# A change to a kernel

A Trainium2 kernel in raw Bass. Each change is traced through the code before it is run; then its result is given, and at the end why.

## The inputs

The reference program's inputs, by name, type and shape:

~~~text
L0_attn_a_X: float32 [8, 256, 128]
L0_attn_a_Wq: float32 [128, 256]
L0_attn_a_Wk: float32 [128, 256]
L0_attn_a_Wv: float32 [128, 256]
L0_attn_a_Wo: float32 [256, 128]
L0_attn_a_lambda_q1: float32 [16, 8]
L0_attn_a_lambda_k1: float32 [16, 8]
L0_attn_a_lambda_q2: float32 [16, 8]
L0_attn_a_lambda_k2: float32 [16, 8]
L0_attn_a_rms_scale: float32 [16]
L0_attn_b_Wq: float32 [128, 128]
L0_attn_b_Wk: float32 [128, 128]
L0_attn_b_Wv: float32 [128, 128]
L0_attn_b_Wo: float32 [128, 128]
L0_ffn_fc1_A: float32 [32, 128, 64]
L0_ffn_fc1_B: float32 [32, 64, 512]
L0_ffn_fc2_A: float32 [32, 512, 64]
L0_ffn_fc2_B: float32 [32, 64, 128]
L0_ffn_fc1_logits: float32 [32]
L0_ffn_fc2_logits: float32 [32]
~~~

## The kernel

This version passes the check below. Parts that the changes do not touch are left out, as marked.

~~~python
from contextlib import ExitStack
import numpy as np
import concourse.bass as bass
from concourse import mybir
F32 = mybir.dt.float32
BF16 = mybir.dt.bfloat16
I32 = mybir.dt.int32
ALU = mybir.AluOpType
ACT = mybir.ActivationFunctionType
AX = mybir.AxisListType.X
P = 128
SEQS, SEQ, D = 8, 256, 128
TILES = SEQS * SEQ // P
FIRST = 1
TPS = SEQ // P
HEADS, DH = 16, 8
DV = 2 * DH
ROOT_OF_INV_DV = 0.25
MAPS = 2 * HEADS
F = 512
FCH = F // P
PRIMS, R = 32, 64
KR = PRIMS * R // P
# ... lines 24 to 39 left out
HMAPS = GMAPS // 2
GROUPS = SEQS * MAPS // GMAPS
UMAPS = 4
UNITS = SEQS * MAPS // UMAPS
UPG = GMAPS // UMAPS
UPS = MAPS // UMAPS
SLOTS = 16
BANKS_U = 3
PROBS = 4
PARTS = 3
L_SHIFT, L_EXP, L_PV, L_OT, L_VAUG = 4, 6, 8, 9, 5
L_DEN, L_DIFF, L_SQ, L_MS, L_ROOT, L_NORM, L_OPT, L_OPROJ, L_STAT = 16, 17, 19, 19, 20, 21, 22, 23, 23
def live(index, count):
    return not isinstance(index, int) or 0 <= index < count
def past(value):
    return not isinstance(value, int) or value > 0
def hybrid_kernel(nc, X, Wq, Wk, Wv, Wo, lq1, lk1, lq2, lk2, rms_scale, bWq, bWk, bWv, bWo,
# ... lines 57 to 59 left out
    parts_dram = nc.dram_tensor("qk_parts", (SEQS, 2, COMPS + 1, P, SEQ), BF16, kind="Internal").ap()
    with ExitStack() as ctx:
# ... lines 62 to 65 left out
        ps = ctx.enter_context(nc.psum_tensor("ps", [P, 8, 512], F32))
        xs = sb("xs", [P, TILES, D])
        moments = sb("moments", [P, TILES, 2])
# ... lines 69 to 71 left out
        rstd = sb("rstd", [P, TILES])
# ... lines 73 to 75 left out
        ident = sb("ident", [P, P])
# ... lines 77 to 92 left out
        lam = sb("lam", [P, HEADS])
# ... lines 94 to 100 left out
        w1 = sb("w1", [P, F])
# ... lines 102 to 105 left out
        qk_parts = sb("qk_parts_sb", [P, PARTS, 2, COMPS, SEQ], BF16)
        qk_rest = sb("qk_rest", [P, 2, 2, 512])
        a1T = sb("a1T", [P, KR, P])
# ... lines 109 to 111 left out
        def carve(at, shape, dt=F32, parts=P):
            n = int(np.prod(shape))
            words = n if dt == F32 else n // 2
            ap = arena[0:parts, at:at + words]
            if dt != F32:
                ap = ap.bitcast(dt)
            names = "abcdef"[:len(shape)]
            if len(shape) > 1:
                ap = ap.rearrange(f"p ({' '.join(names)}) -> p {' '.join(names)}",
                                  **{k: s for k, s in zip(names[1:], shape[1:])})
            return ap, at + words
        a1, at = carve(0, (PRIMS * R,))
        b1, at = carve(at, (KR, F))
        a2, at = carve(at, (FCH, PRIMS, R))
        b2, at = carve(at, (KR, D))
        vaug, at = carve(0, (2, TPS, HEADS, DV + 1))
        rowmax, at = carve(at, (2, TPS, GMAPS))
        shift, at = carve(at, (2, SHIFT_ROWS, SEQ), BF16, GMAPS)
        probs, at = carve(at, (PROBS, BANKS_U, 512))
        ot_sb, at = carve(at, (2, SEQ))
        o_sb, at = carve(at, (2, TPS, MAPS, DV + 1))
        rden, at = carve(at, (TPS, MAPS))
        rden2, at = carve(at, (TPS, HEADS))
        o1, at = carve(at, (TPS, HEADS, DV))
        o2, at = carve(at, (TPS, HEADS, DV))
        o_n, at = carve(at, (TPS, HEADS, DV))
# ... lines 138 to 143 stand in the diff
            return ap.rearrange("p (h t) -> p h t", h=2)
        def stack_rows(slot, side, half, n):
            return stacks[TILE_ROWS * half:TILE_ROWS * half + n, slot, side]
        junk_columns = iter(range(16))
        def load_log_exp(act):
            nc.scalar.preload_act_table_set("natural_log_exp_and_others")
        def load_table(act, function):
            column = next(junk_columns)
            nc.scalar.activation(junk[:, column:column + 1], eps[:], function)
# ... lines 153 to 181 left out
        parts_out = [sem(f"parts_out{i}") for i in range(PARTS)]
# ... lines 183 to 195 left out
        acc_done = sem("acc_done")
        w12_done = sem("w12_done")
        def load_stack(eng, g, slot):
            half = slot % 2
            seq = g // 2
            row = GMAPS * SEQ
            whole = parts_dram[seq, half]
            for w, (q_at, k_at) in enumerate(WINDOWS):
                for h in range(2):
                    src = bass.AP(whole.tensor, whole.offset + q_at * P * SEQ + h * HMAPS * SEQ,
# ... lines 206 to 226 left out
        FGROUPS = 4 + KR
        X_BANK, PROJ_BANKS, ACC_BANK, FT_BANK = 0, (1, 2, 3, 7), 4, 5
        FACTORS = (((0, 1), ()), ((2,), (0,)), ((3,), (1,)), ((), (2,)), ((), (3,)), ((4, 5), ()),
# ... lines 230 to 264 left out
        def factors_tensor(pe, slot):
            def factor_transposes(i):
# ... lines 267 to 272 left out
                for j in range(4):
                    if i < 4:
                        c = 4 * i + j
                        src = a1[:, c * P:(c + 1) * P]
                    else:
                        src = a2[:, j, 2 * (i - 4):2 * (i - 3)].rearrange("p k r -> p (k r)")
# ... lines 279 to 298 left out
            ahead, behind = FACTORS[slot]
# ... lines 300 to 429 left out
        def project_vector(dve):
# ... lines 431 to 499 left out
            for b in range(SEQS):
# ... lines 501 to 511 left out
                if b == 4:
                    dve.wait_ge(acc_done, 4)
                    nc.vector.tensor_copy(w1[:], ps[:, ACC_BANK, :]).then_inc(w12_done, 1)
# ... lines 515 to 563 left out
        scoredT = sem("scoredT")
        exp_done = sem("exp_done")
        masked = sem("masked")
        pv_done = sem("pv_done")
        ot_copied = sem("ot_copied")
        ott_done = sem("ott_done")
        o_copied = sem("o_copied")
        rden_done = sem("rden_done")
        post = sem("post")
        sq_done = sem("sq_done")
        ms_raw = sem("ms_raw")
        ms_log = sem("ms_log")
        normed = sem("normed")
        nT_done = sem("nT_done")
        oT_done = sem("oT_done")
        oproj_done = sem("oproj_done")
        resid_done = sem("resid_done")
        st2_done = sem("st2_done")
# ... lines 582 to 588 stand in the diff
                for j in range(SLOTS):
                    emit(it, j)
                    if it == 0 and j <= HEAD_SLOTS:
                        head(j)
            for j in range(L_STAT - UPS + 1):
                amid(j)
# ... lines 595 to 600 stand in the diff
            return (SLOTS // UPS) * it + (j - lag) // UPS
        def shifts_before(it, j):
            return (SLOTS // UPG) * it + (j - L_SHIFT - 1) // UPG + 1
        def attend_sync(sp):
            sp.wait_ge(parts_out[1], 48)
# ... lines 606 to 616 left out
            for b in range(SEQS - PARTS, SEQS):
                sp.wait_ge(parts_out[b % PARTS], 48 * (b // PARTS + 1))
            for it in range(GROUPS // 4 - 1):
                for k in range(4):
                    g = 4 * it + k
                    store_shift(g + 1, (k + 1) % 4)
                    sp.wait_ge(scoredT, BANKS_U * UPG * (g + 1))
                    load_stack(sp, g + 4, k)
            for g in range(GROUPS - 4, GROUPS - 1):
                store_shift(g + 1, (g + 1) % 4)
# ... lines 627 to 633 stand in the diff
                        mrms.unsqueeze(2).to_broadcast([P, TPS * HEADS, DV]),
                        op=ALU.mult).then_inc(normed, 1)
            for started in (post, normed):
                pool.sem_inc(started, FIRST)
            def emit(it, j):
                n = unit(it, j, L_EXP)
                if live(n, UNITS):
                    r = (j - L_EXP) % PROBS
                    for s in range(BANKS_U):
                        pool.wait_ge(exp_done, BANKS_U * n + s + 1)
# ... lines 644 to 646 left out
                        else:
                            diag = probs[:, r, s, :].rearrange("p (m q) -> p m q", m=UMAPS)
                        nc.gpsimd.affine_select(out=diag, in_=diag, compare_op=ALU.is_ge, fill=0.0, base=0,
                                                pattern=[[0, 2 if s < 2 else UMAPS], [1, P]],
                                                channel_multiplier=-1).then_inc(masked, 1)
                        if s == 1:
                            normalise(it, j)
# ... lines 654 to 660 stand in the diff
                    pool.wait_ge(rden_done, b + 1)
                    if past(b):
                        pool.wait_ge(post, FIRST + 4 * b)
                        pool.wait_ge(normed, FIRST + b)
                    nc.gpsimd.tensor_tensor(rden2, rden.rearrange("p t (h c) -> p t h c", c=2)[:, :, :, 1],
                                            lam[:].unsqueeze(1).to_broadcast([P, TPS, HEADS]),
                                            op=ALU.mult).then_inc(post, 1)
                    nc.gpsimd.tensor_tensor(o1.rearrange("p t h d -> p (t h) d"), num[:, :, 0, 0:DV],
# ... lines 669 to 675 stand in the diff
                    nc.gpsimd.tensor_tensor(
                        o2.rearrange("p t h d -> p (t h) d"), num[:, :, 1, 0:DV],
                        rden2.rearrange("p t h -> p (t h)").unsqueeze(2).to_broadcast([P, TPS * HEADS, DV]),
                        op=ALU.mult).then_inc(post, 1)
                    pool.wait_ge(post, FIRST + 4 * b + 3)
                    nc.gpsimd.tensor_tensor(o1, o1, o2, op=ALU.subtract).then_inc(post, 1)
            turns(pool, emit, amid, lambda slot: None)
        def attend_scalar(act, amid):
            def emit(it, j):
                n = unit(it, j, L_EXP)
                g = group(it, j, L_SHIFT)
                if live(n, UNITS):
                    r = (j - L_EXP) % PROBS
                    if past(n - PROBS + 1):
                        act.wait_ge(pv_done, n - PROBS + 1)
                    for s in range(BANKS_U):
                        act.wait_ge(scoredT, BANKS_U * n + s + 1)
# ... lines 693 to 699 left out
                            inverse_root(it, j)
                if not live(n, UNITS) and (j - L_SHIFT) % UPG == 0 and live(g, GROUPS):
                    shift_high(it, j)
                if not live(n, UNITS):
# ... lines 704 to 717 stand in the diff
                    if u == 0 and past(b - 1):
                        act.wait_ge(post, FIRST + 4 * (b - 1))
                    src = ps[:, M_BANK, 0:TPS * P].rearrange("p (t m d) -> p t m d", t=TPS, m=UMAPS)
                    nc.scalar.copy(o_sb[:, v, :, UMAPS * u:UMAPS * u + UMAPS, :],
                                   src[:, :, :, 0:DV + 1]).then_inc(o_copied, 1)
                columns(it, j)
                b = seq(it, j, L_VAUG)
                if (j - L_VAUG) % UPS == 0 and live(b, SEQS):
                    if past(b - 1):
                        act.wait_ge(pv_done, UPS * (b - 1))
                    nc.scalar.copy(vaug[:, (j - L_VAUG) // UPS % 2].rearrange("p t h d -> p t (h d)"),
                                   values[:, bass.ds(TPS * b, TPS), :, :].rearrange("p t h d -> p t (h d)"))\
# ... lines 730 to 736 stand in the diff
                    nc.scalar.activation(o_n.rearrange("p t h d -> p (t h d)"),
                                         o1.rearrange("p t h d -> p (t h d)"), ACT.Square,
                                         scale=ROOT_OF_INV_DV).then_inc(sq_done, 1)
            def inverse_root(it, j):
                b = seq(it, j, L_ROOT)
                if (j - L_ROOT) % UPS == 0 and live(b, SEQS):
                    act.wait_ge(ms_raw, FIRST + b + 1)
                    nc.scalar.activation(msum, msum, ACT.Ln, bias=eps[:, 0:1]).then_inc(ms_log, 1)
                    act.wait_ge(ms_log, b + 1)
                    if past(b):
                        act.wait_ge(normed, FIRST + b)
# ... lines 748 to 754 stand in the diff
            def shift_high(it, j):
                g, k = group(it, j, L_SHIFT), (j - L_SHIFT) // UPG
                act.wait_ge(maxT_done, g + 1)
                if past(g - 1):
                    for h in range(2):
                        act.wait_ge(shift_in[(k - 2) % 4][h], 32 * (it + (k - 2) // 4 + 1))
                nc.scalar.activation(shift[:, k % 2, 0, :], ps[0:GMAPS, M_BANK, 0:SEQ], ACT.Copy,
                                     scale=-1.0).then_inc(shift_hi, 1)
            def head(slot):
                if slot < HEAD_SLOTS:
                    scale_factors_scalar(act, SEQS + slot)
                if slot == HEAD_SLOTS - 1:
                    act.wait_ge(acc_done, FGROUPS)
                    nc.scalar.copy(w2[:].rearrange("p a b -> p (a b)"), ps[:, ACC_BANK, :]).then_inc(w12_done, 1)
            turns(act, emit, amid, head)
        def attend_vector(dve, amid):
            for started in (ms_raw, resid_done, mom2_done, root):
                dve.sem_inc(started, FIRST)
            def shift_low(it, j):
                g = group(it, j, L_SHIFT)
                if (j - L_SHIFT) % UPG == 0 and live(g, GROUPS):
                    k = (j - L_SHIFT) // UPG
                    dve.wait_ge(shift_hi, g + 1)
                    nc.vector.scalar_tensor_tensor(
                        out=shift[:, k % 2, 1, :], in0=ps[0:GMAPS, M_BANK, 0:SEQ], scalar=-1.0,
                        in1=shift[:, k % 2, 0, :], op0=ALU.mult, op1=ALU.subtract).then_inc(shift_lo, 1)
            def residual(it, j):
                b = seq(it, j, L_OPROJ)
                if (j - L_OPROJ) % UPS == 0 and live(b, SEQS):
                    dve.wait_ge(oproj_done, b + 1)
                    x2 = xs[:, bass.ds(2 * b, 2), :].rearrange("p t d -> p (t d)")
                    nc.vector.tensor_tensor(x2, ps[:, M_BANK, 0:TPS * D], x2, op=ALU.add)\
                        .then_inc(resid_done, 1)
            def mean_squares(it, j):
                b = seq(it, j, L_MS)
                if (j - L_MS) % UPS == 0 and live(b, SEQS):
                    dve.wait_ge(sq_done, b + 1)
                    if past(b):
# ... lines 793 to 798 stand in the diff
                    uu, gs = j % UPG, j // UPG % 2
                    dve.wait_ge(scored, BANKS_U * n + 1)
                    carry_wait(dve, tick_dve)
                    for m in range(UMAPS):
                        block = ps[:, S_BANK, m * P:(m + 1) * P]
                        at = UMAPS * uu + m
# ... lines 805 to 810 left out
                    dve.wait_ge(scored, BANKS_U * (n + 1))
                    nc.vector.tensor_reduce(
                        out=rowmax[:, gs, 1, UMAPS * uu:UMAPS * (uu + 1)],
                        in_=ps[:, S_BANK + 1:S_BANK + 3, :].rearrange("p b (m k) -> p (b m) k", m=2),
                        axis=AX, op=ALU.max).then_inc(maxed, 2)
# ... lines 816 to 822 stand in the diff
                    v = (j - L_DEN) // UPS % 2
                    dve.wait_ge(o_copied, UPS * (b + 1))
# ... lines 825 to 830 stand in the diff
                    token_moments(dve, tick_dve, TPS * b, TPS, st2_done, mom2_done, b, FIRST)
            def head(slot):
                if slot < HEAD_SLOTS:
                    scale_factors_vector(dve, SEQS + slot)
                if slot == HEAD_SLOTS:
                    scaled_wait(dve, FGROUPS - 1)
                    nc.vector.memset(ps[:, O_BANK:O_BANK + 2, 0:SEQ], 0.0).then_inc(cleared, 1)
            turns(dve, emit, amid, head)
        def attend_tensor(pe, amid):
            pe.sem_inc(nT_done, FIRST)
            def scores_wait(it, j, s):
                n = unit(it, j, 0)
                slot = j // UPG % 4
                if live(n, UNITS):
                    if s == 0 and j % UPG == 0:
                        pe.wait_ge(stack_in[slot], 16 * 2 * len(WINDOWS) * (it + 1))
                    if past(n):
                        pe.wait_ge(maxed, BANKS_U * (n - 1) + s + 1)
# ... lines 849 to 870 left out
            def shifted_wait(it, j, s):
                n = unit(it, j, L_EXP)
                jj = j - L_EXP
                if live(n, UNITS):
                    if s == 0 and jj % 2 == 0:
                        pe.wait_ge(shift_in[jj // UPG % 4][jj % UPG // 2], 32 * (it + jj // SLOTS + 1))
                    if past(BANKS_U * n + s - 1):
                        pe.wait_ge(exp_done, BANKS_U * n + s - 1)
                    if n == 0 and s == 1:
                        pe.wait_ge(w12_done, 2)
            def shifted(it, j, s, m):
# ... lines 882 to 887 left out
                if s < 2:
                    last = nc.tensor.matmul(bank[:, m * SEQ:(m + 1) * SEQ], k[:, m0 + 2 * s + m, 0:P],
                                            q[:, m0 + 2 * s + m, :], start=True, stop=True)
                    if m == 1:
                        last.then_inc(scoredT, 1)
                else:
                    last = nc.tensor.matmul(bank[:, m * P:(m + 1) * P], k[:, m0 + m, P:SEQ],
                                            q[:, m0 + m, P:SEQ], start=True, stop=True)
                    if m == UMAPS - 1:
                        last.then_inc(scoredT, 1)
# ... lines 898 to 911 left out
            def weigh_values(it, j, t):
# ... lines 913 to 933 left out
                if t == 1:
                    last.then_inc(pv_done, 1)
            def emit(it, j):
# ... lines 937 to 941 left out
                if (j - L_SHIFT) % UPG == 0 and live(g, GROUPS):
                    k = (j - L_SHIFT) // UPG
                    pe.wait_ge(maxed, BANKS_U * UPG * (g + 1))
# ... lines 945 to 956 left out
                if live(n, UNITS):
# ... lines 958 to 960 left out
                    if (j - L_OPT - 1) % UPS == 0 and live(b, SEQS):
                        pe.wait_ge(oT_done, b + 1)
                    b = seq(it, j, L_OPROJ)
                    if (j - L_OPROJ) % UPS == 0 and live(b, SEQS):
                        pe.wait_ge(resid_done, FIRST + b + 1)
                    pe.wait_ge(ot_copied, n + 1)
                    if past(n):
                        pe.wait_ge(o_copied, n)
# ... lines 969 to 971 left out
                    last.then_inc(ott_done, 1)
                b = seq(it, j, L_OPT)
                if (j - L_OPT) % UPS == 0 and live(b, SEQS):
                    pe.wait_ge(normed, FIRST + b + 1)
                    transposes_copied(it, j + 1)
                    if past(b):
                        pe.wait_ge(resid_done, FIRST + b)
# ... lines 979 to 983 left out
                    last.then_inc(nT_done, 1)
            def transposes_copied(it, j):
                n = unit(it, j, L_OT)
                n = min(n, UNITS) if isinstance(n, int) else n
                if past(n):
                    pe.wait_ge(o_copied, n)
            def output_projection(it, j):
                b = seq(it, j, L_OPROJ)
                if (j - L_OPROJ) % UPS == 0 and live(b, SEQS):
                    pe.wait_ge(oT_done, b + 1)
                    transposes_copied(it, j)
                    for t in range(TPS):
                        for c in range(2):
                            last = nc.tensor.matmul(ps[:, M_BANK, t * D:(t + 1) * D], oT[:, t, c, :],
                                                    wo[:, c, :], start=(c == 0), stop=(c == 1))
                    last.then_inc(oproj_done, 1)
            def head(slot):
                if slot < HEAD_SLOTS:
                    factors_tensor(pe, SEQS + slot)
            turns(pe, emit, amid, head)
# ... lines 1004 to 1017 stand in the diff
                nc.scalar.activation(log_var[:, c], moments[:, c, 1], ACT.Ln, bias=eps[:, 0:1]).then_inc(S["log"], 1)
        def block_rstd(act, S, *blocks):
            for k in blocks:
                c = slice(BT * k, BT * k + BT)
                act.wait_ge(S["log"], k + 1)
                nc.scalar.activation(rstd[:, c], log_var[:, c], ACT.Exp, scale=-0.5).then_inc(S["rstd"], 1)
        def block_shift(dve, S, *blocks):
            for k in blocks:
                c = slice(BT * k, BT * k + BT)
                dve.wait_ge(S["rstd"], k + 1)
                nc.vector.scalar_tensor_tensor(out=shift_ln[:, c], in0=moments[:, c, 0], scalar=-1.0,
                                               in1=rstd[:, c], op0=ALU.mult, op1=ALU.mult).then_inc(S["ln"], 1)
# ... lines 1030 to 1032 left out
        def feed_rows_scalar(act, S, k):
            act.wait_ge(S["ln"], k + 1)
            if k >= 2:
                act.wait_ge(S["xT"], k - 1)
            for t in range(BT):
                last = normed_rows(act, f_xn[:, k % 2, t, :], BT * k + t)
            last.then_inc(S["xn"], 1)
        def feed_columns_scalar(act, S, k):
# ... lines 1041 to 1074 stand in the diff
            if k >= 2:
# ... lines 1076 to 1082 stand in the diff
        def feed_store_sync(sp):
            for k in range(TILES // BT):
                sp.wait_ge(F2["res"], k + 1)
                sp.dma_start(out_tiles[:, BT * k:BT * k + BT, :], xs[:, BT * k:BT * k + BT, :])\
                  .then_inc(F2["stored"], 16)
# ... lines 1088 to 1101 stand in the diff
        oT_l, at = carve(at, (2, TPS * P))
        names = ("log rstd ln xn xT xnT qkv neg exp phi v kv pre prod nd inv oraw o oT oTs out res st mom").split()
        L = {k: sem(f"l_{k}") for k in names}
        PROJ, SUM, BACK = 1, 2, 3
        def slots(eng, emit, amid):
# ... lines 1107 to 1116 left out
        def linear_gpsimd(pool, amid):
            pool.sem_inc(L["oraw"], FIRST)
            def emit(it, u):
                b, w = 2 * it + u - BACK, (u - BACK) % 2
                if live(b, SEQS):
                    pool.wait_ge(L["inv"], b + 1)
                    if past(b - 1):
                        pool.wait_ge(L["oT"], FIRST + b - 1)
# ... lines 1125 to 1129 left out
                    pool.wait_ge(L["oraw"], FIRST + b + 1)
# ... lines 1131 to 1134 left out
                if live(b, SEQS):
                    for t in range(TPS):
                        pool.wait_ge(L["phi"], TPS * b + t + 1)
# ... lines 1138 to 1142 left out
                        nc.gpsimd.tensor_tensor(
# ... lines 1144 to 1146 left out
                            .then_inc(L["kv"], 1)
                        nc.gpsimd.tensor_copy(kv[:, w, t, DH, :], phi[:, w, t, D:2 * D])\
                            .then_inc(L["kv"], 1)
            slots(pool, emit, amid)
        def linear_scalar(act, amid):
            def emit(it, u):
                b = 2 * it + u
                if live(b, SEQS):
                    if past(b - 1):
                        act.wait_ge(L["xT"], b - 1)
# ... lines 1157 to 1159 left out
                    last.then_inc(L["xn"], 1)
                b, w = 2 * it + u - PROJ, (u - PROJ) % 2
                if live(b, SEQS):
                    for t in range(TPS):
                        act.wait_ge(L["qkv"], TPS * b + t + 1)
                        if past(b - 1):
                            act.wait_ge(L["phi"], TPS * (b - 1))
                        nc.scalar.activation(low[:, w, t, :], ps[:, 1 + t, 0:2 * D], ACT.Relu,
                                             scale=-1.0).then_inc(L["neg"], 1)
                        if past(b - 1):
                            act.wait_ge(L["kv"], 2 * TPS * (b - 1))
                        nc.scalar.copy(vb[:, w, t, :], ps[:, 1 + t, 2 * D:3 * D]).then_inc(L["v"], 1)
# ... lines 1172 to 1187 left out
        def linear_vector(dve, amid):
# ... lines 1189 to 1220 left out
            def emit(it, u):
# ... lines 1222 to 1235 left out
                if live(b, SEQS):
                    dve.wait_ge(L["out"], FIRST + b + 1)
                    x2 = xs[:, bass.ds(2 * b, 2), :].rearrange("p t d -> p (t d)")
                    nc.vector.tensor_tensor(x2, ps[:, 7, 256:256 + TPS * D], x2, op=ALU.add)\
                        .then_inc(L["res"], 1)
                    dve.wait_ge(L["res"], b + 1)
                    token_moments(dve, tick_dve, TPS * b, TPS, L["st"], L["mom"], b, at=TPS + BT)
            slots(dve, emit, amid)
        def linear_tensor(pe, amid):
            pe.sem_inc(L["out"], FIRST)
            pe.sem_inc(L["oT"], FIRST)
            def running_sums(it, u, i):
                b, w = 2 * it + u - SUM, (u - SUM) % 2
                if live(b, SEQS):
                    t, e = i // EG, i % EG
                    pe.wait_ge(L["kv"], 2 * TPS * b + 2 * (t + 1))
                    if past(2 * EG * b + i - 3):
                        pe.wait_ge(L["prod"], 2 * EG * b + i - 3)
# ... lines 1254 to 1260 left out
            def emit(it, u):
                b, w = 2 * it + u - PROJ, (u - PROJ) % 2
                if live(b, SEQS):
                    for t in range(TPS):
                        pe.wait_ge(L["xnT"], b + 1)
                        if past(b):
                            pe.wait_ge(L["phi"], TPS * b)
# ... lines 1268 to 1274 left out
                if live(b, SEQS):
                    pe.wait_ge(L["xn"], b + 1)
                    if past(b):
                        pe.wait_ge(L["xnT"], b)
                    for t in range(TPS):
                        last = nc.tensor.transpose(ps[:, 0, t * P:(t + 1) * P], xn[:, u, t, :], ident[:])
                    last.then_inc(L["xT"], 1)
                running_sums(it, u, EG)
                b, w = 2 * it + u - BACK, (u - BACK) % 2
                if live(b, SEQS):
                    pe.wait_ge(L["o"], b + 1)
                    if past(b):
                        pe.wait_ge(L["res"], b)
                    for t in range(TPS):
                        last = nc.tensor.transpose(ps[:, 7, t * P:(t + 1) * P], o[:, w, t, :], ident[:])
                    last.then_inc(L["oT"], 1)
# ... lines 1291 to 1300 left out
        with nc.Block() as block:
# ... lines 1302 to 1306 left out
            @block.gpsimd
            def _(pool):
                project_gpsimd(pool)
                attend_gpsimd(pool, lambda slot: None)
                linear_gpsimd(pool, lambda slot: None)
# ... lines 1312 to 1364 stand in the diff
                        block_log(act, F2, 0, 1)
                        block_rstd(act, F2, 0, 1)
                    if slot == SEQS + 1:
                        feed_rows_scalar(act, F2, 0)
                        feed_rows_scalar(act, F2, 1)
                        feed_columns_scalar(act, F2, 0)
                        feed_columns_scalar(act, F2, 1)
                    if slot == SEQS + 2:
                        load_table(act, ACT.Gelu_apprx_tanh)
                        feed_gelu_scalar(act, F2, 0)
# ... lines 1375 to 1378 left out
                act.wait_ge(L["mom"], 2 * SEQS)
                block_log(act, F2, 2, 3)
                block_rstd(act, F2, 2, 3)
                feed_rows_scalar(act, F2, 2)
                feed_gelu_scalar(act, F2, 1)
                feed_columns_scalar(act, F2, 2)
                feed_rows_scalar(act, F2, 3)
                feed_gelu_scalar(act, F2, 2)
                feed_columns_scalar(act, F2, 3)
                feed_gelu_scalar(act, F2, 3)
# ... lines 1389 to 1412 stand in the diff
                project_vector(dve)
                attend_vector(dve, amid_attend)
                linear_vector(dve, amid_linear)
                dve.wait_ge(L["xn"], SEQS)
                block_shift(dve, F2, 2, 3)
                for k in range(BLOCKS):
                    feed_residual_vector(dve, F2, k)
# ... lines 1420 to 1453 stand in the diff
                        pe.wait_ge(L["phi"], TPS * SEQS)
                        feed_transpose_tensor(pe, F2, 0)
                        feed_transpose_tensor(pe, F2, 1)
                    if slot == SEQS + 2:
                        pe.wait_ge(L["prod"], 2 * EG * SEQS)
                        feed_up_tensor(pe, F2, 0)
# ... lines 1460 to 1465 left out
                pe.wait_ge(L["res"], SEQS)
# ... lines 1467 to 1495 left out
~~~

## The check

Each version is built for the chip and then run in the instruction-level simulator with its race detector on. The run must end, and the outputs must be finite and agree with the reference within bounds. A version can fail by a data race, a semaphore race, a deadlock, NaN or inf, wrong values, a read of memory that it has not written, or a refusal by the build. The simulator fills memory that was never written with NaN and refuses most reads of bytes that still belong to an earlier tile.

## Change 1, to the kernel above

~~~diff
--- before.py
+++ after.py
@@ -138,6 +138,7 @@
         msum, at = carve(at, (TPS * HEADS,))
         mrms, at = carve(at, (TPS * HEADS,))
         oT, at = carve(at, (TPS, 2, P))
+        late_end = at
         def part_of(u, side, part):
             return qk_parts[:, u, :, (Q_COMP, K_COMP)[side][part], :]
         def halves(ap):
@@ -582,7 +583,7 @@
         mom2_done = sem("mom2_done")
         root = sem("root")
         S_BANK, T_BANK, O_BANK, M_BANK = 0, 3, 5, 7
-        TAIL = UPS + 1
+        TAIL_PV = L_PV - 1
         TAIL_OUT = L_OPT - UPS
         def turns(eng, emit, amid, head):
             for it in range(UNITS // SLOTS):
@@ -595,6 +596,8 @@
                 emit(UNITS // SLOTS, j)
         def unit(it, j, lag):
             return SLOTS * it + j - lag
+        def in_tail(it):
+            return it == UNITS // SLOTS
         def group(it, j, lag):
             return (SLOTS // UPG) * it + (j - lag) // UPG
         def seq(it, j, lag):
@@ -627,7 +630,7 @@
         def attend_gpsimd(pool, amid):
             def normalise(it, j):
                 b = seq(it, j, L_NORM)
-                if (j - L_NORM) % UPS == 0 and live(b, SEQS):
+                if (j - L_NORM) % UPS == 0 and live(b, SEQS - 1):
                     pool.wait_ge(root, FIRST + b + 1)
                     nc.gpsimd.tensor_tensor(
                         o_n.rearrange("p t h d -> p (t h) d"), o1.rearrange("p t h d -> p (t h) d"),
@@ -654,7 +657,7 @@
                 else:
                     normalise(it, j)
                 b = seq(it, j, L_DEN)
-                if (j - L_DEN) % UPS == 0 and live(b, SEQS):
+                if (j - L_DEN) % UPS == 0 and live(b, SEQS - 1):
                     v = (j - L_DEN) // UPS % 2
                     num = o_sb[:, v].rearrange("p t (h c) d -> p (t h) c d", c=2)
                     inv = rden.rearrange("p t (h c) -> p (t h) c", c=2)
@@ -669,7 +672,7 @@
                                             inv[:, :, 0:1].to_broadcast([P, TPS * HEADS, DV]),
                                             op=ALU.mult).then_inc(post, 1)
                 b = seq(it, j, L_DIFF)
-                if (j - L_DIFF) % UPS == 0 and live(b, SEQS):
+                if (j - L_DIFF) % UPS == 0 and live(b, SEQS - 1):
                     v = (j - L_DIFF) // UPS % 2
                     num = o_sb[:, v].rearrange("p t (h c) d -> p (t h) c d", c=2)
                     pool.wait_ge(post, FIRST + 4 * b + 1)
@@ -704,14 +707,14 @@
                     squares(it, j)
                     inverse_root(it, j)
                 n = unit(it, j, L_PV)
-                if live(n, UNITS):
+                if live(n, UNITS) and not in_tail(it):
                     r = (j - L_PV) % 2
                     act.wait_ge(pv_done, n + 1)
                     if past(n - 1):
                         act.wait_ge(ott_done, n - 1)
                     nc.scalar.copy(ot_sb[:, r, :], ps[:, O_BANK + r, 0:SEQ]).then_inc(ot_copied, 1)
                 n = unit(it, j, L_OT)
-                if live(n, UNITS):
+                if live(n, UNITS) and not in_tail(it):
                     u, v = (j - L_OT) % UPS, (j - L_OT) // UPS % 2
                     act.wait_ge(ott_done, n + 1)
                     b = seq(it, j, L_OT)
@@ -730,7 +733,7 @@
                         .then_inc(vaug_done, 1)
             def squares(it, j):
                 b = seq(it, j, L_SQ)
-                if (j - L_SQ) % UPS == 0 and live(b, SEQS):
+                if (j - L_SQ) % UPS == 0 and live(b, SEQS - 1):
                     act.wait_ge(post, FIRST + 4 * b + 4)
                     if past(b):
                         act.wait_ge(nT_done, FIRST + b)
@@ -748,7 +751,7 @@
                     nc.scalar.activation(mrms, msum, ACT.Exp, scale=-0.5).then_inc(root, 1)
             def columns(it, j):
                 b = seq(it, j, L_OPT)
-                if (j - L_OPT) % UPS == 0 and live(b, SEQS):
+                if (j - L_OPT) % UPS == 0 and live(b, SEQS) and not in_tail(it):
                     act.wait_ge(nT_done, FIRST + b + 1)
                     nc.scalar.copy(oT.rearrange("p a b c -> p (a b c)"), ps[:, M_BANK, :])\
                         .then_inc(oT_done, 1)
@@ -793,6 +796,61 @@
                         dve.wait_ge(root, FIRST + b)
                     nc.vector.tensor_reduce(out=msum, in_=o_n.rearrange("p t h d -> p (t h) d"), axis=AX,
                                             op=ALU.add).then_inc(ms_raw, 1)
+            def copies(it, j):
+                n = unit(it, j, L_PV)
+                if live(n, UNITS):
+                    r = (j - L_PV) % 2
+                    dve.wait_ge(pv_done, n + 1)
+                    dve.wait_ge(ott_done, n - 1)
+                    nc.vector.tensor_copy(ot_sb[:, r, :], ps[:, O_BANK + r, 0:SEQ]).then_inc(ot_copied, 1)
+                n = unit(it, j, L_OT)
+                if live(n, UNITS):
+                    u, v = (j - L_OT) % UPS, (j - L_OT) // UPS % 2
+                    dve.wait_ge(ott_done, n + 1)
+                    b = seq(it, j, L_OT)
+                    if u == 0:
+                        dve.wait_ge(post, FIRST + 4 * (b - 1))
+                    src = ps[:, M_BANK, 0:TPS * P].rearrange("p (t m d) -> p t m d", t=TPS, m=UMAPS)
+                    nc.vector.tensor_copy(o_sb[:, v, :, UMAPS * u:UMAPS * u + UMAPS, :],
+                                          src[:, :, :, 0:DV + 1]).then_inc(o_copied, 1)
+                b = seq(it, j, L_OPT)
+                if (j - L_OPT) % UPS == 0 and live(b, SEQS):
+                    dve.wait_ge(nT_done, FIRST + b + 1)
+                    nc.vector.tensor_copy(oT.rearrange("p a b c -> p (a b c)"), ps[:, M_BANK, :])\
+                        .then_inc(oT_done, 1)
+            def last_differences():
+                b = SEQS - 1
+                num = o_sb[:, b % 2].rearrange("p t (h c) d -> p (t h) c d", c=2)
+                inv = rden.rearrange("p t (h c) -> p (t h) c", c=2)
+                dve.wait_ge(rden_done, b + 1)
+                dve.wait_ge(normed, FIRST + b)
+                nc.vector.tensor_tensor(rden2, rden.rearrange("p t (h c) -> p t h c", c=2)[:, :, :, 1],
+                                        lam[:].unsqueeze(1).to_broadcast([P, TPS, HEADS]),
+                                        op=ALU.mult).then_inc(post, 1)
+                nc.vector.tensor_tensor(o1.rearrange("p t h d -> p (t h) d"), num[:, :, 0, 0:DV],
+                                        inv[:, :, 0:1].to_broadcast([P, TPS * HEADS, DV]),
+                                        op=ALU.mult).then_inc(post, 1)
+                dve.wait_ge(post, FIRST + 4 * b + 1)
+                nc.vector.tensor_tensor(
+                    o2.rearrange("p t h d -> p (t h) d"), num[:, :, 1, 0:DV],
+                    rden2.rearrange("p t h -> p (t h)").unsqueeze(2).to_broadcast([P, TPS * HEADS, DV]),
+                    op=ALU.mult).then_inc(post, 1)
+                dve.wait_ge(post, FIRST + 4 * b + 3)
+                nc.vector.tensor_tensor(o1, o1, o2, op=ALU.subtract).then_inc(post, 1)
+                dve.wait_ge(post, FIRST + 4 * b + 4)
+                dve.wait_ge(nT_done, FIRST + b)
+                nc.vector.scalar_tensor_tensor(out=o_n.rearrange("p t h d -> p (t h d)"),
+                                               in0=o1.rearrange("p t h d -> p (t h d)"), scalar=1.0 / DV,
+                                               in1=o1.rearrange("p t h d -> p (t h d)"),
+                                               op0=ALU.mult, op1=ALU.mult).then_inc(sq_done, 1)
+            def last_sequence(it, j):
+                b = seq(it, j, L_NORM)
+                if (j - L_NORM) % UPS == 0 and b == SEQS - 1:
+                    dve.wait_ge(root, FIRST + b + 1)
+                    nc.vector.tensor_tensor(
+                        o_n.rearrange("p t h d -> p (t h) d"), o1.rearrange("p t h d -> p (t h) d"),
+                        mrms.unsqueeze(2).to_broadcast([P, TPS * HEADS, DV]),
+                        op=ALU.mult).then_inc(normed, 1)
             def emit(it, j):
                 n = unit(it, j, 0)
                 if live(n, UNITS):
@@ -816,7 +874,9 @@
                     mean_squares(it, j)
                 else:
                     shift_low(it, j)
+                    copies(it, j)
                     residual(it, j)
+                    last_sequence(it, j)
                     mean_squares(it, j)
                 b = seq(it, j, L_DEN)
                 if (j - L_DEN) % UPS == 0 and live(b, SEQS):
@@ -825,6 +885,8 @@
                     if past(b):
                         dve.wait_ge(post, FIRST + 4 * b)
                     nc.vector.reciprocal(rden, o_sb[:, v, :, :, DV]).then_inc(rden_done, 1)
+                if b == SEQS - 1 and (j - L_DEN) % UPS == 0:
+                    last_differences()
                 b = seq(it, j, L_STAT)
                 if (j - L_STAT) % UPS == 0 and live(b, SEQS):
                     dve.wait_ge(resid_done, FIRST + b + 1)
@@ -1004,14 +1066,19 @@
         BT = 4
         BLOCKS = TILES // BT
         SPB = BT // TPS
-        at = 0
-        hT, at = carve(at, (2, FCH, BT * P))
-        f_xn, at = carve(at, (2, BT, D))
-        f_xnT, at = carve(at, (2, BT * P))
-        feed_end = at
+        hT = qk_parts[:].rearrange("p u h c t -> p (u h c t)")[:, 0:4 * FCH * BT * P].bitcast(F32)\
+            .rearrange("p (k c t) -> p k c t", k=2, c=FCH)
+        feed_home = a1T[:].rearrange("p c d -> p (c d)").rearrange("p (u k t) -> p u k t", u=2, k=2)
+        f_xn, f_xnT = feed_home[:, 0].rearrange("p k (t d) -> p k t d", t=BT), feed_home[:, 1]
         def feed_sems(tag):
             return {k: sem(f"{tag}_{k}") for k in "log rstd ln xn xT xnT up gelu down res st mom stored".split()}
         F1, F2 = feed_sems("f1"), feed_sems("f2")
+        def columns_bank(S, k):
+            return k % 2 if S is F2 else 0 if k < BLOCKS - 1 else 7
+        def up_bank(S, k, c):
+            return 2 + c if S is F2 else 1 + c if k < BLOCKS - 1 else 3 + c
+        def down_bank(S, k):
+            return 6 + k % 2 if S is F2 else 5 + k % 2 if k < BLOCKS - 1 else 7
         def block_log(act, S, *blocks):
             for k in blocks:
                 c = slice(BT * k, BT * k + BT)
@@ -1041,34 +1108,50 @@
             act.wait_ge(S["xT"], k + 1)
             if k >= 2:
                 act.wait_ge(S["up"], FCH * (k - 1))
-            nc.scalar.copy(f_xnT[:, k % 2, :], ps[:, k % 2, :]).then_inc(S["xnT"], 1)
+            nc.scalar.copy(f_xnT[:, k % 2, :], ps[:, columns_bank(S, k), :]).then_inc(S["xnT"], 1)
         def feed_gelu_scalar(act, S, k):
             if k >= 2:
                 act.wait_ge(S["down"], k - 1)
             for c in range(FCH):
                 act.wait_ge(S["up"], FCH * k + c + 1)
-                nc.scalar.activation(hT[:, k % 2, c, :], ps[:, 2 + c, :], ACT.Gelu_apprx_tanh)\
+                nc.scalar.activation(hT[:, k % 2, c, :], ps[:, up_bank(S, k, c), :], ACT.Gelu_apprx_tanh)\
                     .then_inc(S["gelu"], 1)
+        def feed_rows_vector(dve, S, k):
+            dve.wait_ge(S["rstd"], k + 1)
+            if k >= 2:
+                dve.wait_ge(S["xT"], k - 1)
+            for t in range(BT):
+                tile = BT * k + t
+                last = nc.vector.tensor_scalar(f_xn[:, k % 2, t, :], xs[:, tile, :], moments[:, tile, 0:1],
+                                               rstd[:, tile:tile + 1], op0=ALU.subtract, op1=ALU.mult)
+            last.then_inc(S["xn"], 1)
+        def feed_columns_vector(dve, S, k):
+            dve.wait_ge(S["xT"], k + 1)
+            if k >= 2:
+                dve.wait_ge(S["up"], FCH * (k - 1))
+            nc.vector.tensor_copy(f_xnT[:, k % 2, :], ps[:, columns_bank(S, k), :]).then_inc(S["xnT"], 1)
         def feed_residual_vector(dve, S, k):
             x4 = xs[:, BT * k:BT * k + BT, :].rearrange("p t d -> p (t d)")
             dve.wait_ge(S["down"], k + 1)
-            nc.vector.tensor_tensor(x4, ps[:, 6 + k % 2, :], x4, op=ALU.add).then_inc(S["res"], 1)
+            nc.vector.tensor_tensor(x4, ps[:, down_bank(S, k), :], x4, op=ALU.add).then_inc(S["res"], 1)
             if S is F1:
                 dve.wait_ge(S["res"], k + 1)
                 token_moments(dve, tick_dve, BT * k, BT, S["st"], S["mom"], k, at=TPS)
         def feed_transpose_tensor(pe, S, k):
             pe.wait_ge(S["xn"], k + 1)
-            if k >= 2:
-                pe.wait_ge(S["xnT"], k - 1)
+            behind = 2 if S is F2 else 1
+            if k >= behind:
+                pe.wait_ge(S["xnT"], k + 1 - behind)
             for t in range(BT):
-                last = nc.tensor.transpose(ps[:, k % 2, t * P:(t + 1) * P], f_xn[:, k % 2, t, :], ident[:])
+                last = nc.tensor.transpose(ps[:, columns_bank(S, k), t * P:(t + 1) * P], f_xn[:, k % 2, t, :],
+                                           ident[:])
             last.then_inc(S["xT"], 1)
-        def feed_up_tensor(pe, S, k):
+        def feed_up_tensor(pe, S, k, chunks=range(FCH)):
             pe.wait_ge(S["xnT"], k + 1)
-            for c in range(FCH):
+            for c in chunks:
                 if k > 0:
                     pe.wait_ge(S["gelu"], FCH * (k - 1) + c + 1)
-                nc.tensor.matmul(ps[:, 2 + c, :], w1[:, c * P:(c + 1) * P], f_xnT[:, k % 2, :],
+                nc.tensor.matmul(ps[:, up_bank(S, k, c), :], w1[:, c * P:(c + 1) * P], f_xnT[:, k % 2, :],
                                  start=True, stop=True).then_inc(S["up"], 1)
         def feed_down_tensor(pe, S, k):
             pe.wait_ge(S["gelu"], FCH * (k + 1))
@@ -1076,7 +1159,7 @@
                 pe.wait_ge(S["res"], k - 1)
             for t in range(BT):
                 for c in range(FCH):
-                    last = nc.tensor.matmul(ps[:, 6 + k % 2, t * D:(t + 1) * D],
+                    last = nc.tensor.matmul(ps[:, down_bank(S, k), t * D:(t + 1) * D],
                                             hT[:, k % 2, c, t * P:(t + 1) * P], w2[:, c, :],
                                             start=(c == 0), stop=(c == FCH - 1))
             last.then_inc(S["down"], 1)
@@ -1088,14 +1171,13 @@
             sp.wait_ge(F2["stored"], 16 * TILES // BT)
         E1 = DH + 1
         EG = 3
-        at = feed_end
+        kv, at = carve(late_end, (2, TPS, E1, D))
+        prod, at = carve(at, (2, E1, D))
+        phi, at = carve(at, (2, TPS, 2 * D))
+        low, at = carve(0, (2, TPS, 2 * D))
         xn, at = carve(at, (2, TPS, D))
         xnT, at = carve(at, (2, TPS * P))
-        low, at = carve(at, (2, TPS, 2 * D))
-        phi, at = carve(at, (2, TPS, 2 * D))
         vb, at = carve(at, (2, TPS, D))
-        kv, at = carve(at, (2, TPS, E1, D))
-        prod, at = carve(at, (2, E1, D))
         nd, at = carve(at, (2, TPS, E1, HEADS))
         inv, at = carve(at, (2, TPS, HEADS))
         o, at = carve(at, (2, TPS, D))
@@ -1312,53 +1394,47 @@
             @block.scalar
             def _(act):
                 def amid_attend(slot):
-                    if slot == TAIL - 3:
+                    if slot == 1:
                         act.wait_ge(mom2_done, FIRST + 2 * SPB * 3)
                         block_log(act, F1, 0, 1, 2)
                         block_rstd(act, F1, 0, 1, 2)
-                    if slot == TAIL - 2:
-                        feed_rows_scalar(act, F1, 0)
-                        feed_rows_scalar(act, F1, 1)
-                    if slot == TAIL - 1:
-                        feed_columns_scalar(act, F1, 0)
-                        feed_columns_scalar(act, F1, 1)
+                    if slot == TAIL_PV - 1:
+                        for b in range(SEQS - PARTS, SEQS):
+                            act.wait_ge(parts_out[b % PARTS], 48 * (b // PARTS + 1))
                         load_table(act, ACT.Gelu_apprx_tanh)
-                    if slot == TAIL + 1:
                         feed_gelu_scalar(act, F1, 0)
+                    if slot == TAIL_PV + 1:
+                        feed_gelu_scalar(act, F1, 1)
+                    if slot == TAIL_PV + 2:
+                        feed_gelu_scalar(act, F1, 2)
                         load_log_exp(act)
                     if slot == TAIL_OUT:
-                        load_table(act, ACT.Gelu_apprx_tanh)
-                        feed_rows_scalar(act, F1, 2)
-                        feed_gelu_scalar(act, F1, 1)
-                        feed_columns_scalar(act, F1, 2)
-                    if slot == TAIL_OUT + 1:
-                        feed_gelu_scalar(act, F1, 2)
-                        load_log_exp(act)
+                        act.wait_ge(F1["mom"], 2)
+                        block_log(act, L, 0)
+                        block_rstd(act, L, 0)
                 def amid_linear(slot):
                     if slot == 0:
+                        act.wait_ge(L["ln"], 1)
+                    if slot == 1:
                         act.wait_ge(mom2_done, FIRST + 2 * SEQS)
                         block_log(act, F1, 3)
                         block_rstd(act, F1, 3)
-                        act.wait_ge(F1["mom"], 2)
-                        block_log(act, L, 0)
-                        block_rstd(act, L, 0)
-                        feed_rows_scalar(act, F1, 3)
-                        feed_columns_scalar(act, F1, 3)
-                        act.wait_ge(L["ln"], 1)
-                    if slot == 1:
                         act.wait_ge(F1["mom"], 2 * 2)
                         block_log(act, L, 1)
                         block_rstd(act, L, 1)
+                    if slot == 2:
+                        act.wait_ge(L["ln"], 2)
                         load_table(act, ACT.Gelu_apprx_tanh)
                         feed_gelu_scalar(act, F1, 3)
                         load_log_exp(act)
-                    if slot == 2:
-                        act.wait_ge(L["ln"], 2)
                     if slot == 3:
+                        act.wait_ge(F1["mom"], 2 * 3)
+                        block_log(act, L, 2)
+                        block_rstd(act, L, 2)
+                    if slot == 4:
                         act.wait_ge(F1["mom"], 2 * BLOCKS)
-                        block_log(act, L, 2, 3)
-                        block_rstd(act, L, 2, 3)
-                    if slot == 4:
+                        block_log(act, L, 3)
+                        block_rstd(act, L, 3)
                         act.wait_ge(L["ln"], BLOCKS)
                     if slot == SEQS:
                         act.wait_ge(L["mom"], 2 * SPB * 2)
@@ -1389,24 +1465,35 @@
             @block.vector
             def _(dve):
                 def amid_attend(slot):
-                    if slot == TAIL - 2:
-                        dve.wait_ge(scoredT, BANKS_U * UNITS)
-                        block_shift(dve, F1, 0, 1, 2)
-                    if slot == TAIL_OUT + 1:
+                    if slot == 2:
+                        dve.wait_ge(acc_done, FGROUPS)
+                        feed_rows_vector(dve, F1, 0)
+                    if slot == 3:
+                        feed_rows_vector(dve, F1, 1)
+                    if slot == 4:
+                        feed_columns_vector(dve, F1, 0)
+                        feed_rows_vector(dve, F1, 2)
+                    if slot == 5:
+                        feed_columns_vector(dve, F1, 1)
+                    if slot == TAIL_PV:
+                        feed_columns_vector(dve, F1, 2)
+                    if slot == TAIL_OUT:
                         feed_residual_vector(dve, F1, 0)
-                def amid_linear(slot):
-                    if slot == 0:
-                        block_shift(dve, F1, 3)
-                        dve.wait_ge(F1["xn"], 2)
                         block_shift(dve, L, 0)
                         feed_residual_vector(dve, F1, 1)
+                    if slot == TAIL_OUT + 1:
+                        feed_residual_vector(dve, F1, 2)
+                def amid_linear(slot):
+                    if slot == 1:
+                        feed_rows_vector(dve, F1, 3)
                         block_shift(dve, L, 1)
-                        feed_residual_vector(dve, F1, 2)
                     if slot == 2:
+                        feed_columns_vector(dve, F1, 3)
+                    if slot == 3:
+                        block_shift(dve, L, 2)
                         feed_residual_vector(dve, F1, 3)
-                    if slot == 3:
-                        dve.wait_ge(F1["xn"], BLOCKS)
-                        block_shift(dve, L, 2, 3)
+                    if slot == 4:
+                        block_shift(dve, L, 3)
                     if slot == SEQS:
                         dve.wait_ge(L["xn"], SPB * 2)
                         block_shift(dve, F2, 0, 1)
@@ -1420,34 +1507,40 @@
             @block.tensor
             def _(pe):
                 def amid_attend(slot):
-                    if slot == TAIL - 1:
+                    if slot == 3:
                         pe.wait_ge(maxed, BANKS_U * UNITS)
                         feed_transpose_tensor(pe, F1, 0)
+                    if slot == 4:
                         feed_transpose_tensor(pe, F1, 1)
-                    if slot == TAIL:
+                    if slot == 5:
+                        feed_up_tensor(pe, F1, 0, range(2))
+                    if slot == TAIL_PV - 1:
                         pe.wait_ge(exp_done, BANKS_U * UNITS)
+                        feed_up_tensor(pe, F1, 0, range(2, FCH))
+                        feed_transpose_tensor(pe, F1, 2)
+                    if slot == TAIL_PV + 1:
+                        feed_up_tensor(pe, F1, 1, range(2))
+                    if slot == TAIL_PV + 2:
+                        feed_up_tensor(pe, F1, 1, range(2, FCH))
                         pe.wait_ge(ot_copied, UNITS)
-                        feed_up_tensor(pe, F1, 0)
-                        feed_up_tensor(pe, F1, 1)
-                        feed_transpose_tensor(pe, F1, 2)
-                        pe.wait_ge(o_copied, UNITS)
                         feed_down_tensor(pe, F1, 0)
                         feed_up_tensor(pe, F1, 2)
+                        feed_down_tensor(pe, F1, 1)
+                    if slot == TAIL_OUT + 1:
+                        feed_down_tensor(pe, F1, 2)
                 def amid_linear(slot):
                     if slot == 0:
+                        pe.wait_ge(F1["xnT"], BLOCKS - 1)
+                    if slot == 1:
+                        pe.wait_ge(F1["gelu"], FCH * (BLOCKS - 1))
+                    if slot == 2:
                         pe.wait_ge(resid_done, FIRST + SEQS)
-                        feed_down_tensor(pe, F1, 1)
                         feed_transpose_tensor(pe, F1, 3)
-                        feed_down_tensor(pe, F1, 2)
-                        pe.wait_ge(F1["xnT"], BLOCKS)
-                    if slot == 1:
+                        pe.wait_ge(F1["res"], BLOCKS - 1)
                         feed_up_tensor(pe, F1, 3)
-                        pe.wait_ge(F1["gelu"], FCH * (BLOCKS - 1) + 1)
-                    if slot == 2:
+                        pe.wait_ge(F1["gelu"], FCH * BLOCKS)
+                    if slot == 3:
                         feed_down_tensor(pe, F1, 3)
-                        pe.wait_ge(F1["gelu"], FCH * BLOCKS)
-                        pe.wait_ge(F1["res"], BLOCKS - 1)
-                    if slot == 3:
                         pe.wait_ge(F1["res"], BLOCKS)
                     if slot == SEQS + 1:
                         pe.wait_ge(L["xnT"], SEQS)
~~~

### Trace

1. The diff, in order.
- `late_end = at` is recorded after `oT`; `TAIL` becomes `TAIL_PV` = 7, with `TAIL_OUT` = 22 - 8 = 14. `in_tail(it)` is new.
- GpSimd's normalise, denominator and difference blocks stop at `SEQS - 1`, so sequence 7 leaves them; `post` and `normed` are touched.
- ScalarE drops its copies to `ot_sb`, `o_sb` and `oT` in the tail, and the squares of sequence 7.
- VectorE gains `copies`, `last_differences`, `last_sequence`. They touch banks 5, 6, 7 and `pv_done`, `ott_done`, `ot_copied`, `o_copied`, `oT_done`, `post`, `sq_done`, `normed`.
- VectorE's `emit` calls `shift_low`, `copies`, `residual`, `last_sequence`, `mean_squares` in that order when no score unit is live.
- `hT` moves into `qk_parts`, and `f_xn`, `f_xnT` into `a1T`; bank functions replace fixed banks for F1.
- The linear layer's buffers are carved again from `late_end` and 0.
- The `amid_attend` and `amid_linear` schedules of the three engines are redrawn.

2. Tail numbers. UNITS = 8*32/4 = 64, UPS = 8, and `emit(UNITS // SLOTS, j)` gives it = 4 with j = 0 to 15. The OT unit is 64 + j - 9: 55 at j = 0, 62 at j = 7, 63 at j = 8. The PV unit is 56 + j, with the last, 63, at j = 7. For lag 23, `seq(4, 7, 23)` = 8 + (-16)//8 = 6, and j = 15 gives 7. For lag 22, j = 6 and 14 give sequences 6 and 7.

3. Do ScalarE and VectorE race on `ot_copied`? ScalarE's last copy is unit 55 at it = 3, j = 15. VectorE's first is unit 56 at tail j = 0, whose `ott_done` wait reaches only 55. Before it, though, `shift_low(it, j)` at j = 0 has g = 16 + (-4)//4 = 15 (with UPG 4, as `jj % UPG // 2` indexing two halves suggests) and waits `shift_hi` for 16. That increment is ScalarE's tail shift, issued behind its unit-55 copy on a queue the Trainium skill's PSUM page calls strict FIFO. The new copies follow it. For `o_copied`, unit 55's `ott_done` wait for 56 also stands behind TensorE's `pe.wait_ge(o_copied, n)`. The handover is ordered.

4. Do the operands of `last_differences` arrive in order? It runs at j = 8. The reciprocal waits `o_copied` 64 and `post` 29, then `rden_done` 8 and `normed` 8 guard `rden` and `o1`. The increments give `post` 30, 31, 32, 33, and the waits at 30, 32 and 33 name those values. `scalar=1.0 / DV` equals 0.25 squared. `nT_done` 8 frees `o_n`. Read alone, this part is ordered.

5. Does `hT` overwrite bytes still leaving by DMA? ScalarE waits the final count of each `parts_out` before `feed_gelu_scalar(act, F1, 0)`. The rewrite of `a1T` follows `dve.wait_ge(acc_done, FGROUPS)`. The size needs 8192 bf16 elements from 1536*COMPS; COMPS stands in omitted lines, so that is unsettled.

6. VectorE is now one queue doing copies and residuals. Can a copy wait on TensorE work that itself waits on a later residual? Tail j = 6 first. TensorE transposes unit 61 into bank 7, then for sequence 6 waits `transposes_copied(it, j + 1)`, which is `o_copied` 62. VectorE's `copies` at j = 6 covers unit 61, giving 62, then copies `oT` after `nT_done` 8, giving `oT_done` 7. No residual is due at j = 6, so this slot proceeds.

7. Tail j = 7 on TensorE. `output_projection` waits `oT_done` 7 and `o_copied` 62, both available, and raises `oproj_done` to 7. The transpose block has
`if (j - L_OPROJ) % UPS == 0 and live(b, SEQS):`
`pe.wait_ge(resid_done, FIRST + b + 1)`
before its transposes and `last.then_inc(ott_done, 1)`. With b = 6 the wait asks for 1 + 6 + 1 = 8. `resid_done` starts at FIRST = 1 and gains one per residual; sequences 0 to 5 bring it to 7. Only the residual of sequence 6 makes it 8.

8. Tail j = 7 on VectorE. `copies(it, j)` comes first. Its PV half needs `pv_done` 64 and `ott_done` 62. Its OT half has n = 62 and executes `dve.wait_ge(ott_done, n + 1)`, so 63. Behind that in program order stands `residual(it, j)`, where b = 6 and `.then_inc(resid_done, 1)` would give 8.

9. Is `ott_done` 63 the increment of the blocked TensorE block? The assignment of n for it is in omitted lines, so the lag must be tested. `transposes_copied` uses `unit(it, j, L_OT)` and waits `o_copied` for exactly the units before slot j. At j = 6 the column transposes require 62 copies, which covers a unit-61 transpose in the same slot. Were unit 62 already transposed at j = 6, its bank-7 result would be overwritten before any copy. The printed lines therefore fix lag 9: unit 62 is transposed at j = 7, behind the `resid_done` wait.

10. Can another instruction break the circle? `ott_done` is raised once per unit, and units 0 to 61 give 62. `resid_done` is raised only by VectorE's initial increment and `residual`. The tail schedule places no residual of sequence 6 before j = 7; the one `feed_residual_vector` of F1 in the tail uses `F1["res"]`, from slot 14. Previously the unit-62 copy stood on ScalarE, leaving VectorE free to reach the residual. Moving it ahead of `residual` on the same queue creates the circle: VectorE holds at `ott_done` 63, TensorE at `resid_done` 8.

11. Could the PV half at j = 7 stop VectorE earlier still? It needs `pv_done` 64, the weighing of unit 63. Whether that is issued before or after the `resid_done` wait is in omitted lines. Either order leaves VectorE short of `residual`.

12. Remaining places. At j = 15 no OT unit is live, so the residual of sequence 7 has no such partner. F1 block 3 uses banks 3 to 7 behind `resid_done` and `F1["res"]` waits. The carve from 0 places `low`, `xn`, `xnT` and `vb` over attention buffers, and some of their first writes lie in omitted lines; they come after the stuck slot.

13. Weighing. The step 7 and 8 circle depends on no timing: both waits are reached on every schedule that arrives at tail slot 7. The unresolved `qk_parts` size is only a possibility, and the engine handover is ordered by `shift_hi`. The forecast is a hang, with VectorE and TensorE waiting on each other in the attention tail.

Verdict before the run: it deadlocks (chance of passing: 4 in 100).

### Result

The version deadlocked.

~~~text
DeadlockException: Deadlock detected!
simulate(): machine quiescent with 11 timeline(s) still parked — deadlock:
  Core 0: DVE waits for PE, PE waits for DVE.
  Core 0: DVE is stuck at I-3446 (TensorCopy, kernel.py:814): ott_done (Sem178) is 62 and must be >= 63. PE I-6974 (Matmult, kernel.py:1032) would add 1, but comes 2 instructions after I-6972, where PE is stuck; 1 more instruction would add to it.
  Core 0: PE is stuck at I-6972 (EventSemaphore, just before kernel.py:1032): resid_done (Sem189) is 7 and must be >= 8. DVE I-3448 (TensorTensor, kernel.py:789) would add 1, but comes 1 instruction after I-3446, where DVE is stuck; 1 more instruction would add to it.
  Core 0: PL is stuck at I-1048 (EventSemaphore, just before kernel.py:1225): l_phi (Sem228) is 0 and must be >= 1. DVE I-3557 (TensorScalarPtr, kernel.py:1300) would add 1, but comes 74 instructions after I-3446, where DVE is stuck; 15 more instructions would add to it.
  Core 0: SP is stuck at I-327 (DMACopy, kernel.py:1169): f2_res (Sem215) is 0 and must
~~~

## Trying a fix

Steps 7 to 10 found this circle. In the message, DVE I-3446 is the unit-62 copy holding at `ott_done` 62 of 63. PE I-6972 holds at `resid_done` 7 of 8, which only DVE I-3448, the residual queued behind that copy, can supply.

~~~diff
--- before.py
+++ after.py
@@ -875,6 +875,6 @@
                 else:
                     shift_low(it, j)
+                    residual(it, j)
                     copies(it, j)
-                    residual(it, j)
                     last_sequence(it, j)
                     mean_squares(it, j)
~~~

At tail j = 7 the residual now needs only `oproj_done` 7, whose printed waits, `oT_done` 7 and `o_copied` 62, were met at j = 6. It makes `resid_done` 8, so unit 62 can be transposed and then copied. At j = 15 no copy is live, and `shift_low` still orders the handover. The main risk is a race or overlap in the recarved buffers or the feed schedule, hidden until now and partly in omitted lines. Chance of passing: 77 in 100.

The patched version passed the check.

The run confirms that issuing the residual ahead of the copies removes the circle; the patched version was not run on a chip. It cures the fault and leaves the change's moved work in place. It gives up the PV copy of unit 63 going ahead of the residual. The try also needs `output_projection` to be issued ahead of TensorE's `resid_done` wait at j = 7. Its call stands in omitted lines, and the pass bears that order out. Keeping the tail's `o_sb` copy on ScalarE instead was not tried, and would take back part of the change.

## Why change 1 failed

The code and the message decide the case: an engine's queue is held at an unmet wait, so an increment queued behind that wait cannot release it. Before the change the tail's `o_sb` copies stood on ScalarE, which left VectorE free to reach the residual. A chip would hang too, since the Trainium skill's PSUM page calls VectorE's queue strict FIFO and has TensorE's matmuls start in program order.

The trace in hindsight. Steps 7, 8 and 10 decided it. Step 9 inferred the lag from `transposes_copied` because the assignment is in omitted lines; the message confirms that the increment stands behind the `resid_done` wait. Step 11's doubt about `pv_done` is settled: VectorE got past the PV half. Step 3 took UPG = 4 from an index, GMAPS being omitted; its handover is not contradicted. Step 5's size question rested on the omitted COMPS, and step 12 on omitted first writes. The deadlock message speaks to neither, but the patched version keeps both carvings and passed the check. One detail of step 10 is false: the tail schedules three `feed_residual_vector` calls of F1, two at slot 14 and one at slot 15, not one. All three raise `F1["res"]`, so its conclusion stands.

To carry over. When work moves to another engine, check for each wait that moves with it whether the increment it needs stands, directly or through other engines, behind a wait for an instruction later on the new engine's queue.
